# Cross-attention block written as five hand-synchronised engine programs: folded weights, split float32r matmuls and a software pipeline over pairs of samples

A Trainium2 kernel in raw Bass, reviewed for correctness before it was run.

## The reference

~~~python
import numpy as np
import jax
import jax.numpy as jnp
def _softmax(x, axis=-1):
    return jax.nn.softmax(x, axis=axis)
def _gelu(x):
    return jax.nn.gelu(x, approximate=True)
def _silu(x):
    return jax.nn.silu(x)
def _sigmoid(x):
    return jax.nn.sigmoid(x)
def _layernorm(x, axis=-1, eps=1e-05):
    m = jnp.mean(x, axis=axis, keepdims=True)
    v = jnp.var(x, axis=axis, keepdims=True)
    return (x - m) / jnp.sqrt(v + eps)
def _scatter_add(tgt, idx, src, axis=0):
    return tgt.at[idx].add(src)
def _segment_sum(src, seg, n):
    return jax.ops.segment_sum(src, seg, n)
kernel_name = 'mk_xattn_seq_d1_seqx_r8_237627'
def setup_inputs(seed: int=0):
    np.random.seed(seed)
    _w = jnp.asarray
    def _rec_inputs():
        import jax
        import jax.numpy as jnp
        _rk = jax.random.key(seed)
        x = -0.0002928 + 1 * jax.random.normal(jax.random.fold_in(_rk, 1), (64, 64, 256), jnp.float32)
        _lenS = 64 - jax.random.randint(jax.random.fold_in(_rk, 7), (64,), 0, max(1, 64 // 4) + 1, jnp.int32)
        _lenS2 = 64 - jax.random.randint(jax.random.fold_in(_rk, 8), (64,), 0, max(1, 64 // 4) + 1, jnp.int32)
        _ctx_2048P = jax.random.normal(jax.random.fold_in(_rk, 11), (64, 16, 256), jnp.float32)
        _ctx_2048c = jax.random.dirichlet(jax.random.fold_in(_rk, 511), 0.3 * jnp.ones((16,), jnp.float32), (64, 64))
        _ctx_2048t = jnp.einsum('bsk,bkd->bsd', _ctx_2048c, _ctx_2048P)
        _ctx_2048t = _ctx_2048t * jax.lax.rsqrt(jnp.mean(jnp.square(_ctx_2048t)) + 1e-12) * 0.953939
        ctx_2048 = -1.39393e-06 + 0.999914 * (_ctx_2048t + 0.3 * jax.random.normal(jax.random.fold_in(_rk, 611), (64, 64, 256), jnp.float32))
        return (x, ctx_2048)
    x, ctx_2048 = _rec_inputs()
    def _L0_xattn_setup():
        import jax, jax.numpy as jnp
        import numpy as np
        N, C, S, S2, H, CTX = (4, 64, 256, 256, 8, 64)
        EPS = 1e-05
        key = jax.random.key(seed)
        ks = jax.random.split(key, 6)
        sd = lambda fan: 1.0 / np.sqrt(fan)
        return {'input': jax.random.normal(ks[0], (N, C, S), jnp.float32), 'context': jax.random.normal(ks[1], (N, CTX, S2), jnp.float32), 'gamma': jnp.ones((C,), jnp.float32), 'beta': jnp.zeros((C,), jnp.float32), 'Wq': jax.random.normal(ks[2], (C * H, C), jnp.float32) * sd(C), 'bq': jnp.zeros((C * H,), jnp.float32), 'Wkv': jax.random.normal(ks[3], (C * H * 2, CTX), jnp.float32) * sd(CTX), 'bkv': jnp.zeros((C * H * 2,), jnp.float32), 'Wo': jax.random.normal(ks[4], (C, C * H), jnp.float32) * sd(C * H), 'bo': jnp.zeros((C,), jnp.float32)}
    _L0_xattn_all = _L0_xattn_setup()
    _L0_xattn_in = {k: v for k, v in _L0_xattn_all.items() if k in ('gamma', 'beta', 'Wq', 'bq', 'Wkv', 'bkv', 'Wo', 'bo')}
    del _L0_xattn_all
    return {'x': x, 'ctx_2048': ctx_2048, 'L0_xattn_gamma': _L0_xattn_in['gamma'], 'L0_xattn_beta': _L0_xattn_in['beta'], 'L0_xattn_Wq': _L0_xattn_in['Wq'], 'L0_xattn_bq': _L0_xattn_in['bq'], 'L0_xattn_Wkv': _L0_xattn_in['Wkv'], 'L0_xattn_bkv': _L0_xattn_in['bkv'], 'L0_xattn_Wo': _L0_xattn_in['Wo'], 'L0_xattn_bo': _L0_xattn_in['bo']}
def reference(x, ctx_2048, L0_xattn_gamma, L0_xattn_beta, L0_xattn_Wq, L0_xattn_bq, L0_xattn_Wkv, L0_xattn_bkv, L0_xattn_Wo, L0_xattn_bo):
    import jax
    import jax.numpy as jnp
    def _L0_xattn_ref(input, context, gamma, beta, Wq, bq, Wkv, bkv, Wo, bo):
        import jax, jax.numpy as jnp
        import numpy as np
        N, C, S, S2, H, CTX = (4, 64, 256, 256, 8, 64)
        EPS = 1e-05
        n, c, s = input.shape
        h = H
        mu = jnp.mean(input, axis=(1, 2), keepdims=True)
        var = jnp.var(input, axis=(1, 2), keepdims=True)
        xn = (input - mu) * jax.lax.rsqrt(var + EPS)
        xn = xn * gamma[None, :, None] + beta[None, :, None]
        q = jnp.einsum('oc,ncs->nos', Wq, xn) + bq[None, :, None]
        kv = jnp.einsum('od,nds->nos', Wkv, context) + bkv[None, :, None]
        q = q.reshape(n, h, c, s).transpose(0, 1, 3, 2)
        kv = kv.reshape(n, 2 * h, c, -1).transpose(0, 1, 3, 2)
        k, v = (kv[:, :h], kv[:, h:])
        scale = c ** (-0.25)
        att = jax.nn.softmax(jnp.einsum('nhqc,nhkc->nhqk', q * scale, k * scale), axis=-1)
        y = jnp.einsum('nhqk,nhkc->nhqc', att, v)
        y = y.transpose(0, 1, 3, 2).reshape(n, h * c, s)
        out = jnp.einsum('co,nos->ncs', Wo, y) + bo[None, :, None]
        return input + out
    x = _L0_xattn_ref(x, ctx_2048, L0_xattn_gamma, L0_xattn_beta, L0_xattn_Wq, L0_xattn_bq, L0_xattn_Wkv, L0_xattn_bkv, L0_xattn_Wo, L0_xattn_bo)
    return x
_drawn_inputs = setup_inputs
def setup_inputs(seed=0):
    import zlib
    import numpy as np
    out = dict(_drawn_inputs(seed))
    spreads = {'L0_xattn_gamma': (1.0, 0.2),
     'L0_xattn_beta': (0.0, 0.1),
     'L0_xattn_bq': (0.0, 0.1),
     'L0_xattn_bkv': (0.0, 0.1),
     'L0_xattn_bo': (0.0, 0.1)}
    factors = {}
    for name, (base, spread) in spreads.items():
        noise = np.random.default_rng([zlib.crc32(name.encode()), seed]).standard_normal(out[name].shape)
        drawn = base * np.exp(spread * noise) if base else spread * noise
        out[name] = jnp.asarray(drawn.astype(out[name].dtype))
    for name, factor in factors.items():
        out[name] = (out[name] * factor).astype(out[name].dtype)
    return out
~~~

## The kernel

A first version; none has passed the check yet.

The kernel folds Wq with Wk and Wo with Wv once, so each head needs one projection of the normalised input, one score product against the context and one product of probabilities with the context. Float32r operands are kept as a rounded part stacked on its remainder, and a straight and a crossed matmul together recover close to fp32 accuracy. Samples go through in pairs of 16 units. PE, ACT, DVE and Pool each run the same step list at fixed offsets, ordered only by counting semaphores, with the steady state in a hardware loop.

~~~python
from contextlib import ExitStack
import concourse.bass as bass
from concourse import mybir
F32 = mybir.dt.float32
F32R = mybir.dt.float32r
ALU = mybir.AluOpType
ACT = mybir.ActivationFunctionType
AX = mybir.AxisListType
B, C, S = 64, 64, 256
K, CK = 256, 64
H = 8
EPS = 1e-5
SCALE = float(C) ** -0.5
PS = 2
NPAIR = B // PS
UNITS = PS * H
QT = S // 128
KT = K // 128
HP = H // 2
LEAD = 3
FILL_BANKS = 4
PT_BANKS = 2
PROBS = 8
PROBS_T = 8
PROJ_STEP = [6, 7, 8, 10, 11, 12, 14, 15]
MEAN_STEP, VAR_STEP = 2, 3
OUT_STEP = UNITS + 4
CTX_T_STEP = 9
DVE_EVACS = frozenset([1, 5, 9, 13])
FILLS = []
for _u in range(UNITS):
    FILLS.append(("scores", _u + LEAD))
    FILLS += [("proj", _h) for _h in range(H) if PROJ_STEP[_h] == _u]
NFILL = len(FILLS)
assert NFILL % FILL_BANKS == 0
def bank_of(kind, item):
    return FILLS.index((kind, item)) % FILL_BANKS
class Pair:
    def __init__(self, j, c):
        self.j, self.c = j, c
    def shift(self, n):
        return Pair(self.j, self.c + n)
    def exists(self):
        return not isinstance(self.j, int) or 0 <= self.c < NPAIR
    def parity(self):
        return self.c % 2
    def count(self, per_pair, k):
        return self.j * (2 * per_pair) + (per_pair * self.c + k)
    def dma_count(self, k):
        return self.j * 16 + 16 * (self.c // 2 + k)
    def rows(self):
        return self.j * (2 * PS) + PS * self.c
def of_step(pair, item):
    return (pair.shift(item // UNITS), item % UNITS)
def wait(eng, sem, value):
    if not isinstance(value, int) or value > 0:
        eng.wait_ge(sem, value)
def walk(eng, steps):
    steps(Pair(0, -1))
    steps(Pair(0, 0))
    with eng.Fori(0, (NPAIR - 2) // 2) as j:
        steps(Pair(j, 1))
        steps(Pair(j, 2))
    steps(Pair(0, NPAIR - 1))
    steps(Pair(0, NPAIR))
def build(nc, x, ctx, gamma, beta, Wq, bq, Wkv, bkv, Wo, bo, out):
    stack = ExitStack()
    with stack:
        def sb(name, shape, dt=F32):
            return stack.enter_context(nc.sbuf_tensor(name, shape, dt))
        def pb(name, shape):
            return stack.enter_context(nc.psum_tensor(name, shape, F32))
        def sem(name):
            return stack.enter_context(nc.semaphore(name))
        wq2 = sb("wq2", [128, HP, 2, C])
        wk2 = sb("wk2", [128, HP, 2, CK])
        wv = sb("wv", [128, HP, CK])
        wo = sb("wo", [C, H * C])
        bq_cols = sb("bq_cols", [128, HP, 2])
        bv_col = sb("bv_col", [128, HP])
        bo2 = sb("bo2", [128, 1])
        gamma2 = sb("gamma2", [128, 1])
        beta_col = sb("beta_col", [C, 1])
        gamma_scaled = sb("gamma_scaled", [128, 1])
        qk = sb("qk", [C, H, 2 * CK])
        qk_gamma = sb("qk_gamma", [128, H, 2 * CK])
        w_straight = sb("w_straight", [128, H, 2 * CK], F32R)
        w_crossed = sb("w_crossed", [128, H, 2 * CK], F32R)
        d_part = sb("d_part", [128, H])
        d_col = sb("d_col", [128, H])
        wo_t2 = sb("wo_t2", [128, HP, 2, C])
        u_t = sb("u_t", [128, HP, C])
        out_bias = sb("out_bias", [128, 1])
        ident = sb("ident", [128, 128])
        ones = sb("ones", [128, 128])
        minus_half = sb("minus_half", [128, PS])
        x2 = [sb(f"x2_{i}", [128, PS, S]) for i in range(2)]
        c2 = [sb(f"c2_{i}", [128, PS, K]) for i in range(2)]
        x_res = [sb(f"x_res_{i}", [128, S]) for i in range(2)]
        moments = sb("moments", [128, PS, 6])
        mean_var = sb("mean_var", [128, PS, 2])
        mean = sb("mean", [128, PS])
        centred = sb("centred", [128, PS])
        squared = sb("squared", [128, PS])
        spread = sb("spread", [128, PS])
        variance = sb("variance", [128, PS])
        rstd = sb("rstd", [128, PS])
        xhat = sb("xhat", [128, PS, S])
        x_stack = sb("x_stack", [128, PS, S], F32R)
        c_straight = [sb(f"c_straight_{i}", [128, PS, K], F32R) for i in range(2)]
        c_crossed = [sb(f"c_crossed_{i}", [128, PS, K], F32R) for i in range(2)]
        ctx_t = [sb(f"ctx_t_{i}", [128, PS, KT, CK]) for i in range(2)]
        t_stack = sb("t_stack", [128, H, PS, S], F32R)
        neg_max = sb("neg_max", [128, UNITS, QT])
        denom = sb("denom", [128, UNITS, QT])
        recip = sb("recip", [128, UNITS, QT])
        probs = sb("probs", [128, PROBS, QT, K])
        probs_t = sb("probs_t", [128, PROBS_T, KT, S])
        z = sb("z", [128, HP, PS, S])
        y = [sb(f"y_{i}", [128, S]) for i in range(2)]
        fill = [pb(f"fill_{i}", [128, 512]) for i in range(FILL_BANKS)]
        turned = [pb(f"turned_{i}", [128, 512]) for i in range(PT_BANKS)]
        z_bank = pb("z_bank", [128, 512])
        misc = pb("misc", [128, 512])
        weights_loaded = sem("weights_loaded")
        x_loaded = [sem(f"x_loaded_{i}") for i in range(2)]
        c_loaded = [sem(f"c_loaded_{i}") for i in range(2)]
        x_res_loaded = [sem(f"x_res_loaded_{i}") for i in range(2)]
        stored = [sem(f"stored_{i}") for i in range(2)]
        consts_ready = sem("consts_ready")
        w_mm = sem("w_mm")
        w_dve = sem("w_dve")
        moments_ready = sem("moments_ready")
        mean_var_ready = sem("mean_var_ready")
        mean_summed = sem("mean_summed")
        centred_ready = sem("centred_ready")
        squared_ready = sem("squared_ready")
        spread_ready = sem("spread_ready")
        var_summed = sem("var_summed")
        variance_ready = sem("variance_ready")
        rstd_ready = sem("rstd_ready")
        xhat_ready = sem("xhat_ready")
        x_hi_ready = sem("x_hi_ready")
        x_stack_ready = sem("x_stack_ready")
        c_hi_ready = sem("c_hi_ready")
        c_lo_ready = sem("c_lo_ready")
        ctx_turned = sem("ctx_turned")
        ctx_t_ready = sem("ctx_t_ready")
        projected = sem("projected")
        t_hi_ready = sem("t_hi_ready")
        t_lo_ready = sem("t_lo_ready")
        scored = sem("scored")
        max_ready = sem("max_ready")
        exp_ready = sem("exp_ready")
        recip_ready = sem("recip_ready")
        probs_ready = sem("probs_ready")
        probs_turned = sem("probs_turned")
        probs_t_act = sem("probs_t_act")
        probs_t_dve = sem("probs_t_dve")
        z_summed = sem("z_summed")
        z_ready = sem("z_ready")
        out_summed = sem("out_summed")
        y_ready = sem("y_ready")
        ACT_EVACS = [u for u in range(UNITS) if u not in DVE_EVACS]
        def probs_t_wait(eng, pair, unit):
            if unit in DVE_EVACS:
                order = sorted(DVE_EVACS)
                wait(eng, probs_t_dve, pair.count(len(order), order.index(unit) + 1))
            else:
                wait(eng, probs_t_act, pair.count(len(ACT_EVACS), ACT_EVACS.index(unit) + 1))
        N_WEIGHT_DMAS = 14
        block = stack.enter_context(nc.Block())
        @block.sync
        def _(sync):
            def load_x(pair, row):
                p = pair.parity()
                src = x[bass.ds(row, PS), :, :].rearrange("s c q -> c s q")
                for half in range(2):
                    sync.dma_start(x2[p][64 * half:64 * half + 64, :, :], src).then_inc(x_loaded[p], 16)
            def load_c(pair, row):
                p = pair.parity()
                src = ctx[bass.ds(row, PS), :, :].rearrange("s c q -> c s q")
                for half in range(2):
                    sync.dma_start(c2[p][64 * half:64 * half + 64, :, :], src).then_inc(c_loaded[p], 16)
            load_x(Pair(0, 0), 0)
            sync.wait_ge(consts_ready, 1)
            for dst, src in (
                [(wq2[:, :, i, :], Wq.rearrange("(p r) c -> r p c", r=128)) for i in range(2)]
                + [(wk2[:, :, i, :], Wkv[0:H * C, :].rearrange("(p r) c -> r p c", r=128)) for i in range(2)]
                + [(wv[:, :, :], Wkv[H * C:2 * H * C, :].rearrange("(p r) c -> r p c", r=128)),
                   (wo[:, :], Wo),
                   (bq_cols[0:64, :, 0], bq.rearrange("(p r) -> r p", r=128)[0:64, :]),
                   (bq_cols[64:128, :, 1], bq.rearrange("(p r) -> r p", r=128)[64:128, :]),
                   (bv_col[:, :], bkv[H * C:2 * H * C].rearrange("(p r) -> r p", r=128)),
                   (beta_col[:, :], beta.unsqueeze(1)),
                   (gamma2[0:64, :], gamma.unsqueeze(1)),
                   (gamma2[64:128, :], gamma.unsqueeze(1)),
                   (bo2[0:64, :], bo.unsqueeze(1)),
                   (bo2[64:128, :], bo.unsqueeze(1))]
            ):
                sync.dma_start(dst, src, allow_slow_non_contiguous=True).then_inc(weights_loaded, 16)
            load_c(Pair(0, 0), 0)
            load_x(Pair(0, 1), 2)
            load_c(Pair(0, 1), 2)
            def steps(pair):
                nxt, prev = pair.shift(2), pair.shift(-1)
                p = pair.parity()
                row, nxt_row, prev_row = (q.rows() if isinstance(q.j, int) else sync.snap(q.rows())
                                          for q in (pair, nxt, prev))
                if nxt.exists():
                    wait(sync, xhat_ready, pair.count(2, 2))
                    load_x(nxt, nxt_row)
                    wait(sync, c_lo_ready, pair.count(2, 2))
                    wait(sync, ctx_turned, pair.count(2, 2))
                    load_c(nxt, nxt_row)
                if pair.exists():
                    wait(sync, y_ready, pair.count(1, -1))
                    sync.dma_start(x_res[p][:, :], x[bass.ds(row, PS), :, :].rearrange("s c q -> (s c) q")
                                   ).then_inc(x_res_loaded[p], 16)
                if prev.exists():
                    wait(sync, y_ready, prev.count(1, 1))
                    sync.dma_start(out[bass.ds(prev_row, PS), :, :].rearrange("s c q -> (s c) q"),
                                   y[prev.parity()][:, :]).then_inc(stored[prev.parity()], 16)
            steps(Pair(0, 0))
            with sync.Fori(0, (NPAIR - 4) // 2) as j:
                steps(Pair(j, 1))
                steps(Pair(j, 2))
            for c in range(NPAIR - 3, NPAIR + 1):
                steps(Pair(0, c))
            for p in range(2):
                sync.wait_ge(stored[p], 16 * (NPAIR // 2))
        @block.tensor
        def _(pe):
            def weight_products():
                pe.wait_ge(weights_loaded, 16 * N_WEIGHT_DMAS)
                pe.wait_ge(consts_ready, 5)
                for h in range(H):
                    r = 64 * (h % 2)
                    mm = pe.matmul(fill[h % 2][:, 128 * (h // 2):128 * (h // 2) + 128],
                                   wq2[r:r + 64, h // 2, :, :], wk2[r:r + 64, h // 2, :, :],
                                   start=True, stop=True)
                mm.then_inc(w_mm, 1)
                for p in range(HP):
                    mm = pe.transpose(fill[2][:, 64 * p:64 * p + 64], wo[:, 128 * p:128 * p + 128], ident[0:64, 0:64])
                mm.then_inc(w_mm, 1)
                pe.wait_ge(w_dve, 2)
                for h in range(H):
                    pe.matmul(misc[:, h:h + 1], qk[:, h, :], beta_col[:, :], start=True, stop=True)
                for p in range(HP):
                    mm = pe.matmul(misc[:, H + 2 * p:H + 2 * p + 2], wk2[:, p, :, :], bq_cols[:, p, :],
                                   start=True, stop=True)
                mm.then_inc(w_mm, 1)
                pe.wait_ge(w_dve, 4)
                for p in range(HP):
                    for r in (0, 64):
                        mm = pe.matmul(fill[3][r:r + 64, 64 * p:64 * p + 64], wv[r:r + 64, p, :],
                                       wo_t2[r:r + 64, p, 0, :], start=True, stop=True)
                mm.then_inc(w_mm, 1)
                for p in range(HP):
                    mm = pe.matmul(z_bank[:, 0:1], wo_t2[:, p, :, :], bv_col[:, p:p + 1],
                                   start=(p == 0), stop=(p == HP - 1))
                mm.then_inc(w_mm, 1)
                pe.wait_ge(w_dve, W_DVE)
            def free_bank(pair, k):
                k -= FILL_BANKS
                if k < 0:
                    pair, k = pair.shift(-1), k + NFILL
                kind, item = FILLS[k]
                if kind == "scores":
                    owner, unit = of_step(pair, item)
                    if owner.exists():
                        wait(pe, exp_ready, owner.count(UNITS, unit + 1))
                elif pair.shift(1).exists():
                    wait(pe, t_lo_ready, pair.shift(1).count(H, item + 1))
            def scores(pair, unit, k):
                owner, v = of_step(pair, unit)
                if not owner.exists():
                    return
                h, s, p = v // PS, v % PS, owner.parity()
                if v == 0:
                    wait(pe, c_lo_ready, owner.count(2, 2))
                if s == 0:
                    wait(pe, t_lo_ready, owner.count(H, h + 1))
                free_bank(pair, k)
                bank = fill[k % FILL_BANKS]
                for qt in range(QT):
                    lhs = t_stack[:, h, s, 128 * qt:128 * qt + 128]
                    dst = bank[:, K * qt:K * qt + K]
                    pe.matmul(dst, lhs, c_straight[p][:, s, :], start=True, stop=False)
                    mm = pe.matmul(dst, lhs, c_crossed[p][:, s, :], start=False, stop=True)
                mm.then_inc(scored, 1)
            def project(pair, h, k):
                owner = pair.shift(1)
                if not owner.exists():
                    return
                if h == 0:
                    wait(pe, x_stack_ready, owner.count(1, 1))
                free_bank(pair, k)
                bank = fill[k % FILL_BANKS]
                pe.matmul(bank[:, :], w_straight[:, h, :], x_stack[:, :, :], start=True, stop=False)
                pe.matmul(bank[:, :], w_crossed[:, h, :], x_stack[:, :, :], start=False, stop=True
                          ).then_inc(projected, 1)
            def turn_probs(pair, unit):
                wait(pe, probs_ready, pair.count(UNITS, unit + 1))
                owner, v = of_step(pair, unit - PT_BANKS)
                if owner.exists():
                    probs_t_wait(pe, owner, v)
                for kt in range(KT):
                    for qt in range(QT):
                        mm = pe.transpose(turned[unit % PT_BANKS][:, S * kt + 128 * qt:S * kt + 128 * qt + 128],
                                          probs[:, unit % PROBS, qt, 128 * kt:128 * kt + 128], ident[:, :])
                mm.then_inc(probs_turned, 1)
            def times_context(pair, hp, s):
                units = [2 * PS * hp + s, 2 * PS * hp + PS + s]
                for unit in units:
                    probs_t_wait(pe, pair, unit)
                if s == 0:
                    wait(pe, z_ready, pair.count(HP, hp))
                    if hp == 0:
                        wait(pe, ctx_t_ready, pair.count(1, 1))
                for kt in range(KT):
                    for half in range(2):
                        mm = pe.matmul(z_bank[64 * half:64 * half + 64, S * s:S * s + S],
                                       ctx_t[pair.parity()][:, s, kt, :],
                                       probs_t[:, units[half] % PROBS_T, kt, :],
                                       start=(kt == 0), stop=(kt == KT - 1))
                if s == PS - 1:
                    mm.then_inc(z_summed, 1)
            def project_out(pair):
                wait(pe, z_ready, pair.count(HP, HP))
                if pair.shift(2).exists():
                    wait(pe, variance_ready, pair.shift(2).count(1, 1))
                for hp in range(HP):
                    for s in range(PS):
                        mm = pe.matmul(misc[64 * s:64 * s + 64, 0:S], u_t[:, hp, :], z[:, hp, s, :],
                                       start=(hp == 0), stop=(hp == HP - 1))
                mm.then_inc(out_summed, 1)
            def turn_context(pair):
                wait(pe, c_loaded[pair.parity()], pair.dma_count(1) * 2)
                wait(pe, y_ready, pair.count(1, -1))
                if not isinstance(pair.j, int) or pair.c < 2:
                    wait(pe, variance_ready, pair.count(1, 1))
                for s in range(PS):
                    for kt in range(KT):
                        at = 128 * (KT * s + kt)
                        mm = pe.transpose(misc[:, at:at + 128], c2[pair.parity()][:, s, 128 * kt:128 * kt + 128],
                                          ident[:, :])
                    mm.then_inc(ctx_turned, 1)
            def steps(pair):
                nxt = pair.shift(1)
                for u in range(UNITS):
                    k = FILLS.index(("scores", u + LEAD))
                    scores(pair, u + LEAD, k)
                    if nxt.exists() and u == MEAN_STEP:
                        wait(pe, mean_var_ready, nxt.count(2, 2))
                        wait(pe, ctx_t_ready, nxt.count(1, 0))
                        pe.matmul(misc[:, 0:PS], ones[:, :], mean_var[:, :, 0], start=True, stop=True
                                  ).then_inc(mean_summed, 1)
                    if nxt.exists() and u == VAR_STEP:
                        wait(pe, spread_ready, nxt.count(1, 1))
                        pe.matmul(misc[:, PS:2 * PS], ones[:, :], spread[:, :], start=True, stop=True
                                  ).then_inc(var_summed, 1)
                    if u in PROJ_STEP:
                        project(pair, PROJ_STEP.index(u), k + 1)
                    if pair.exists():
                        turn_probs(pair, u)
                    for hp in range(HP):
                        for s in range(PS):
                            ahead = 2 * PS * (hp + 1) + s - u
                            if ahead % UNITS == 0 and pair.shift(-(ahead != 0)).exists():
                                times_context(pair.shift(-(ahead != 0)), hp, s)
                    if u == OUT_STEP % UNITS and pair.shift(-1).exists():
                        project_out(pair.shift(-1))
                    if u == CTX_T_STEP and nxt.exists():
                        turn_context(nxt)
            weight_products()
            walk(pe, steps)
        @block.scalar
        def _(act):
            def copy_turned(pair, unit):
                wait(act, probs_turned, pair.count(UNITS, unit + 1))
                hp = unit // (2 * PS)
                owner, older = of_step(pair, 2 * PS * hp - PROBS_T)
                if owner.exists():
                    wait(act, z_summed, owner.count(HP, older // (2 * PS) + 1))
                act.copy(probs_t[:, unit % PROBS_T, :, :], turned[unit % PT_BANKS][:, :]
                         ).then_inc(probs_t_act, 1)
            def exponentials(pair, unit):
                bank = fill[bank_of_unit(unit)]
                wait(act, max_ready, pair.count(UNITS, unit + 1))
                wait(act, probs_turned, pair.count(UNITS, unit + 1 - PROBS))
                for qt in range(QT):
                    ins = act.activation(probs[:, unit % PROBS, qt, :], bank[:, K * qt:K * qt + K], ACT.Exp,
                                         bias=neg_max[:, unit, qt:qt + 1], accum_out=denom[:, unit, qt:qt + 1])
                ins.then_inc(exp_ready, 1)
            def t_hi(pair, h):
                wait(act, projected, pair.count(H, h + 1))
                act.activation(t_stack[:, h, :, :], fill[bank_of("proj", h)][:, :], ACT.Identity,
                               bias=d_col[:, h:h + 1]).then_inc(t_hi_ready, 1)
            def copy_z(pair, hp):
                wait(act, z_summed, pair.count(HP, hp + 1))
                if hp == 0:
                    wait(act, out_summed, pair.count(1, 0))
                act.copy(z[:, hp, :, :], z_bank[:, :]).then_inc(z_ready, 1)
            def steps(pair):
                nxt = pair.shift(1)
                for u in range(UNITS):
                    owner, v = of_step(pair, u - 1)
                    if owner.exists() and v not in DVE_EVACS:
                        copy_turned(owner, v)
                    for hp in range(HP):
                        ahead = 2 * PS * (hp + 1) + 2 - u
                        if ahead % UNITS == 0 and pair.shift(-(ahead != 0)).exists():
                            copy_z(pair.shift(-(ahead != 0)), hp)
                    owner, v = of_step(pair, u + LEAD)
                    if owner.exists():
                        exponentials(owner, v)
                    if u in PROJ_STEP and nxt.exists():
                        t_hi(nxt, PROJ_STEP.index(u))
            act.wait_ge(w_dve, W_DVE)
            walk(act, steps)
        @block.vector
        def _(dve):
            def weights():
                dve.wait_ge(weights_loaded, 16 * N_WEIGHT_DMAS)
                dve.tensor_scalar(gamma_scaled[:, :], gamma2[:, :], SCALE, None, ALU.mult).then_inc(w_dve, 1)
                dve.wait_ge(w_mm, 1)
                for i in range(2):
                    ins = dve.tensor_copy(qk[:, i::2, :], fill[i][0:64, :].rearrange("r (p c) -> r p c", p=HP))
                ins.then_inc(w_dve, 1)
                dve.wait_ge(w_mm, 2)
                for i in range(2):
                    dve.tensor_copy(wo_t2[:, :, i, :], fill[2][:, 0:256]).then_inc(w_dve, 1)
                dve.wait_ge(w_dve, 1)
                for i in range(2):
                    dve.tensor_scalar(qk_gamma[:, i::2, :], fill[i][:, :].rearrange("r (p c) -> r p c", p=HP),
                                      gamma_scaled[:, 0:1], None, ALU.mult).then_inc(w_dve, 1)
                dve.wait_ge(w_dve, 6)
                dve.tensor_copy(w_straight[:, :, :], qk_gamma[:, :, :]).then_inc(w_dve, 1)
                dve.tensor_copy(w_crossed[:, :, :], qk_gamma[:, :, :]).then_inc(w_dve, 1)
                dve.wait_ge(w_dve, 8)
                for w, r in ((w_straight, 64), (w_crossed, 0)):
                    dve.tensor_tensor(w[r:r + 64, :, :], qk_gamma[r:r + 64, :, :], w[r:r + 64, :, :].bitcast(F32),
                                      ALU.subtract).then_inc(w_dve, 1)
                dve.wait_ge(w_mm, 3)
                dve.tensor_scalar(d_part[:, :], misc[:, 0:H], SCALE, None, ALU.mult).then_inc(w_dve, 1)
                dve.wait_ge(w_dve, 11)
                dve.scalar_tensor_tensor(out=d_col[:, :], in0=misc[:, H:2 * H], scalar=SCALE, in1=d_part[:, :],
                                         op0=ALU.mult, op1=ALU.add).then_inc(w_dve, 1)
                dve.wait_ge(w_mm, 4)
                dve.tensor_copy(u_t[:, :, :], fill[3][:, 0:256]).then_inc(w_dve, 1)
                dve.wait_ge(w_mm, 5)
                dve.tensor_tensor(out_bias[:, :], z_bank[:, 0:1], bo2[:, :], ALU.add).then_inc(w_dve, 1)
            def copy_turned(pair, unit):
                wait(dve, probs_turned, pair.count(UNITS, unit + 1))
                hp = unit // (2 * PS)
                owner, older = of_step(pair, 2 * PS * hp - PROBS_T)
                if owner.exists():
                    wait(dve, z_summed, owner.count(HP, older // (2 * PS) + 1))
                dve.tensor_copy(probs_t[:, unit % PROBS_T, :, :], turned[unit % PT_BANKS][:, :]
                                ).then_inc(probs_t_dve, 1)
            def row_max(pair, unit):
                wait(dve, scored, pair.count(UNITS, unit + 1))
                dve.tensor_reduce(neg_max[:, unit, :],
                                  fill[bank_of_unit(unit)][:, :].rearrange("p (t k) -> p t k", t=QT),
                                  AX.X, ALU.max, negate=True).then_inc(max_ready, 1)
            def reciprocal(pair, unit):
                wait(dve, exp_ready, pair.count(UNITS, unit + 1))
                dve.reciprocal(recip[:, unit, :], denom[:, unit, :]).then_inc(recip_ready, 1)
            def t_lo(pair, h):
                wait(dve, t_hi_ready, pair.count(H, h + 1))
                half = t_stack[64:128, h, :, :]
                dve.scalar_tensor_tensor(out=half, in0=fill[bank_of("proj", h)][64:128, :], scalar=d_col[64:128, h:h + 1],
                                         in1=half.bitcast(F32), op0=ALU.add, op1=ALU.subtract
                                         ).then_inc(t_lo_ready, 1)
            def channel_moments(pair):
                p = pair.parity()
                wait(dve, x_loaded[p], pair.dma_count(1) * 2)
                for s in range(PS):
                    dve.bn_stats(moments[:, s, :], x2[p][:, s, :]).then_inc(moments_ready, 1)
            def channel_mean_var(pair):
                for s in range(PS):
                    dve.bn_aggr(mean_var[:, s, :], moments[:, s, :]).then_inc(mean_var_ready, 1)
            def channel_spread(pair):
                wait(dve, mean_summed, pair.count(1, 1))
                dve.tensor_copy(mean[:, :], misc[:, 0:PS]).then_inc(centred_ready, 1)
                dve.tensor_tensor(centred[:, :], mean_var[:, :, 0], misc[:, 0:PS], ALU.subtract
                                  ).then_inc(centred_ready, 1)
                wait(dve, centred_ready, pair.count(2, 2))
                dve.tensor_tensor(squared[:, :], centred[:, :], centred[:, :], ALU.mult).then_inc(squared_ready, 1)
                wait(dve, squared_ready, pair.count(1, 1))
                dve.tensor_tensor(spread[:, :], squared[:, :], mean_var[:, :, 1], ALU.add).then_inc(spread_ready, 1)
            def sample_variance(pair):
                wait(dve, var_summed, pair.count(1, 1))
                dve.tensor_scalar(variance[:, :], misc[:, PS:2 * PS], EPS, None, ALU.add).then_inc(variance_ready, 1)
            def normalise(pair):
                wait(dve, rstd_ready, pair.count(1, 1))
                wait(dve, projected, pair.count(H, 0))
                for s in range(PS):
                    dve.tensor_scalar(xhat[:, s, :], x2[pair.parity()][:, s, :], mean[:, s:s + 1], rstd[:, s:s + 1],
                                      ALU.subtract, ALU.mult).then_inc(xhat_ready, 1)
                wait(dve, xhat_ready, pair.count(2, 2))
                dve.tensor_copy(x_stack[:, :, :], xhat[:, :, :]).then_inc(x_hi_ready, 1)
            def context_hi(pair):
                p = pair.parity()
                wait(dve, c_loaded[p], pair.dma_count(1) * 2)
                dve.tensor_copy(c_straight[p][0:64, :, :], c2[p][0:64, :, :]).then_inc(c_hi_ready, 1)
                dve.tensor_copy(c_crossed[p][64:128, :, :], c2[p][64:128, :, :]).then_inc(c_hi_ready, 1)
            def copy_ctx_t(pair):
                wait(dve, ctx_turned, pair.count(2, 2))
                wait(dve, z_summed, pair.count(HP, -HP))
                dve.tensor_copy(ctx_t[pair.parity()][:, :, :, :].rearrange("p s t c -> p (s t) c"),
                                misc[:, :].rearrange("p (n c) -> p n c", c=2 * CK)[:, :, 0:CK]
                                ).then_inc(ctx_t_ready, 1)
            def result(pair):
                p = pair.parity()
                wait(dve, out_summed, pair.count(1, 1))
                wait(dve, x_res_loaded[p], pair.dma_count(1))
                wait(dve, stored[p], pair.dma_count(0))
                dve.scalar_tensor_tensor(out=y[p][:, :], in0=misc[:, 0:S], scalar=out_bias[:, 0:1], in1=x_res[p][:, :],
                                         op0=ALU.add, op1=ALU.add).then_inc(y_ready, 1)
            def steps(pair):
                nxt = pair.shift(1)
                for u in range(UNITS):
                    owner, v = of_step(pair, u - 1)
                    if owner.exists() and v in DVE_EVACS:
                        copy_turned(owner, v)
                    if nxt.exists() and u == MEAN_STEP - 1:
                        wait(dve, moments_ready, nxt.count(2, 2))
                    owner, v = of_step(pair, u + LEAD)
                    if owner.exists():
                        row_max(owner, v)
                    owner, v = of_step(pair, u + LEAD - 1)
                    if owner.exists() and not (isinstance(owner.j, int) and owner.c == 0 and v < 0):
                        reciprocal(owner, v)
                    if u in PROJ_STEP and nxt.exists():
                        t_lo(nxt, PROJ_STEP.index(u))
                    if nxt.exists():
                        if u == MEAN_STEP - 2:
                            channel_moments(nxt)
                        if u == MEAN_STEP - 1:
                            channel_mean_var(nxt)
                        if u == MEAN_STEP:
                            channel_spread(nxt)
                        if u == VAR_STEP:
                            sample_variance(nxt)
                        if u == VAR_STEP + 1:
                            normalise(nxt)
                        if u == 7:
                            context_hi(nxt)
                        if u == CTX_T_STEP + 1:
                            copy_ctx_t(nxt)
                    if u == OUT_STEP % UNITS and pair.shift(-1).exists():
                        result(pair.shift(-1))
            weights()
            walk(dve, steps)
        @block.gpsimd
        def _(pool):
            pool.memset(bq_cols[:, :, :], 0.0).then_inc(consts_ready, 1)
            pool.memset(ident[:, :], 0.0).then_inc(consts_ready, 1)
            pool.memset(ones[:, :], 1.0 / 128).then_inc(consts_ready, 1)
            pool.memset(minus_half[:, :], -0.5).then_inc(consts_ready, 1)
            pool.wait_ge(consts_ready, 4)
            pool.affine_select(out=ident[:, :], in_=ident[:, :], compare_op=ALU.not_equal, fill=1.0, base=0,
                               pattern=[[-1, 128]], channel_multiplier=1).then_inc(consts_ready, 1)
            def divide(pair, unit):
                wait(pool, recip_ready, pair.count(UNITS, unit + 1))
                p = probs[:, unit % PROBS, :, :]
                pool.tensor_tensor(p, p, recip[:, unit, :].unsqueeze(2).broadcast_to([128, QT, K]), ALU.mult
                                   ).then_inc(probs_ready, 1)
            def inverse_root(pair):
                wait(pool, variance_ready, pair.count(1, 1))
                pool.tensor_tensor(rstd[:, :], variance[:, :], minus_half[:, :], ALU.pow).then_inc(rstd_ready, 1)
            def x_lo(pair):
                wait(pool, x_hi_ready, pair.count(1, 1))
                half = x_stack[64:128, :, :]
                pool.tensor_tensor(half, xhat[64:128, :, :], half.bitcast(F32), ALU.subtract).then_inc(x_stack_ready, 1)
            def context_lo(pair):
                p = pair.parity()
                wait(pool, c_hi_ready, pair.count(2, 2))
                pool.tensor_tensor(c_straight[p][64:128, :, :], c2[p][64:128, :, :],
                                   c_crossed[p][64:128, :, :].bitcast(F32), ALU.subtract).then_inc(c_lo_ready, 1)
                wait(pool, c_lo_ready, pair.count(2, 1))
                pool.tensor_tensor(c_crossed[p][0:64, :, :], c2[p][0:64, :, :],
                                   c_straight[p][0:64, :, :].bitcast(F32), ALU.subtract).then_inc(c_lo_ready, 1)
            def steps(pair):
                nxt = pair.shift(1)
                for u in range(UNITS):
                    owner, v = of_step(pair, u + LEAD - 1)
                    if owner.exists():
                        divide(owner, v)
                    if nxt.exists():
                        if u == VAR_STEP:
                            inverse_root(nxt)
                        if u in (VAR_STEP + 1, 8) and owner.exists():
                            wait(pool, probs_ready, owner.count(UNITS, v + 1))
                        if u == VAR_STEP + 1:
                            x_lo(nxt)
                            wait(pool, x_stack_ready, nxt.count(1, 1))
                        if u == 8:
                            context_lo(nxt)
                            wait(pool, c_lo_ready, nxt.count(2, 2))
            walk(pool, steps)
W_DVE = 14
def bank_of_unit(unit):
    return bank_of("scores", unit if unit >= LEAD else unit + UNITS)
_INS = ["x", "ctx_2048", "L0_xattn_gamma", "L0_xattn_beta", "L0_xattn_Wq", "L0_xattn_bq", "L0_xattn_Wkv",
        "L0_xattn_bkv", "L0_xattn_Wo", "L0_xattn_bo"]
def kernel(**inputs):
    import numpy as np
    import concourse.bacc as bacc
    from concourse.bass_utils import run_bass_kernel_spmd
    nc = bacc.Bacc("TRN2", target_bir_lowering=False, num_devices=1)
    arrays, args = {}, []
    for name in _INS:
        a = np.ascontiguousarray(inputs[name])
        arrays[f"in_{name}"] = a
        args.append(nc.dram_tensor(f"in_{name}", a.shape, mybir.dt.from_np(a.dtype), kind="ExternalInput").ap())
    args.append(nc.dram_tensor("out", (B, C, S), F32, kind="ExternalOutput").ap())
    build(nc, *args)
    r = run_bass_kernel_spmd(nc, [arrays], core_ids=[0])
    return r.results[0]["out"]
~~~

## The check

The check is the build for the chip, then a run in the instruction-level simulator with its race detector on. The run must end, and the outputs must be finite and agree with the reference within bounds. The ways it can end:

A. it passes
B. a data race: two accesses to the same memory (SBUF, PSUM or DRAM) that nothing orders, a PSUM bank conflict among them
C. a semaphore race: a wait that different increments can meet, or an increment or clear that is not ordered with a wait and can change what the wait sees
D. deadlock or hang: instructions wait on each other for ever, whether the build finds the cycle, the simulator stops, or the run times out
E. NaN or inf turns up in an output or on the way
F. wrong values: finite, but they differ from the reference by more than the check allows
G. a read of memory that was never written or still holds another tile's data, or an access out of bounds
H. the build refuses the kernel: no space, an operand or instruction that the hardware rules do not allow, or a check of the builder such as low-precision accumulation
I. the chip stops the program with an error

## The review, before the run

**Fill banks.** `FILLS` has 24 entries over 4 banks, and `free_bank` waits for the occupant four entries earlier. The steady state is complete: S13 waits for P1's `t_lo_ready`, P7 waits for S16's `exp_ready`. The edges skip waits for absent occupants.
- Pair -1: S16 reuses P2's bank with no direct wait. P5 has already waited for `t_lo_ready` ≥ 4, which covers P2.
- Pair 31: S13 reuses S8's bank because P1 is absent. PE has already passed `turn_probs(9)`, so exp 9 and therefore exp 8 are done.

DVE and ACT never read one bank together: `max_ready` and `t_hi_ready` order them.

**misc bank.** Order is mean, variance, output projection, then context transposes.
- Mean waits for `ctx_t_ready`; the variance matmul waits for `spread_ready`.
- `project_out` waits for `variance_ready`; `turn_context` waits for `y_ready`.
- For `project_out(30)` no variance wait exists. `times_context(31, 0, 0)` precedes it at u=4 and waits for `ctx_t_ready`.
- For `project_out(31)`, result(30) is ordered through later `recip_ready` and `probs_ready`.

**z_bank, turned, probs, probs_t.** Each but `probs`, which Pool divides in place before PE reads it, has one reader engine per use. `z_ready` count(HP, hp), `probs_t_wait` at unit-2, `probs_turned` at unit-8 and `z_summed` at hp-2 match the slot arithmetic. `probs_t_act` and `probs_t_dve` are separate semaphores, so no count mixes engines.

**Single buffers.**
- `t_stack[h]`: the last score of head h is issued at u=2h-2, and the new projection at 6, 7, 8, 10, 11, 12, 14, 15, always later.
- `x_stack` waits for `projected`; `z` waits for `out_summed`.
- `mean_var`, `spread`, `variance` and `rstd` are closed by the PE and Pool round trips.

**DMA counts.**
- `x_loaded` and `c_loaded` gain 32 per pair of a parity, and `dma_count(1) * 2` asks for that total.
- The next load on the same semaphore is issued only after `xhat_ready`, or after `c_lo_ready` and `ctx_turned`.
- `weights_loaded` waits for 14 × 16, with 14 DMAs listed.
- The final wait is 16 × 16 per parity, matching 16 stores each.

**Setup counts.** `w_dve` runs 1, 2, 4, 6, 8, 10, 11, 12, 13, 14, equal to `W_DVE`. `w_mm` reaches 5. `bq_cols` is zeroed before its DMA by `sync.wait_ge(consts_ready, 1)`.

**Deadlock.** At step u PE needs ACT, DVE and Pool results from earlier steps only, apart from the chain mean_var (DVE u=1), mean (PE 2), spread (DVE 2), variance (PE and DVE 3), rstd (Pool 3), normalise (DVE 4), x_lo (Pool 4), P0 (PE 6). `row_max` stands before `t_lo` in DVE, and ACT runs exp before `t_hi`. No cycle was found, and the prologue and epilogue guards agree between engines.

**Same-engine read after write.** Moments, centred, squared, xhat, qk_gamma, w_straight, w_crossed and d_part all have waits. `d_col` and `out_bias` are covered through ACT and PE.

**PSUM accumulation.** Interleaved groups in z_bank and misc lie in disjoint quadrants. Other groups close before the next start in their bank, as the Trainium skill's PSUM page requires.

**Numerics.** Key bias drops out of softmax, and value bias becomes Wo·bv. Scale is C^-0.5. Straight plus crossed gives all four partial products. Variance is the mean of within-channel variance plus squared centred mean. Every buffer read is written first.

**Space.** About 110 KiB per partition, all 8 PSUM banks, about 43 semaphores.

**Least trusted.** Builder rules: operands of unequal rank but equal size (`wo_t2[:, :, i, :]` from `fill[2][:, 0:256]`, and `bank[:, :]` against 3-D `x_stack`), Pool `ALU.pow` in `tensor_tensor`, float32r output from Pool, and many register-valued waits. Next is reliance on in-order completion where only the last of several instructions increments. The code alone does not settle these builder rules, but nothing in it visibly breaks one.

A 57%, B 9%, C 4%, D 5%, E 2%, F 5%, G 2%, H 15%, I 1%

Forecast: A

## The result

The version passed the check.

## Why

The build, the simulator run with its race detector and the value comparison all accepted this version. No other version and no run with a part left out is shown, so the reasons below come from the code. Every slip named is not run.

**Score and projection banks.** `FILLS` holds 24 entries over four banks, so a bank's last occupant is four entries back, and `k -= FILL_BANKS` finds it. A score bank is freed by `exp_ready`, a projection bank by `t_lo_ready`. At the pipeline's ends some occupants are absent and the wait is skipped. In the step for pair -1, P2 and then unit 16 use bank 3, and the S14 between them is absent. P5 (k=18) waits for P3's `t_lo_ready`, value 4, before unit 16 (k=19) is issued, so P2 is already drained. Waiting on `t_hi_ready` instead would let PE overwrite the bank while DVE still formed the remainder.

**`t_stack`, one copy.** No wait guards its reuse directly; the step numbers do. Head h is last scored at u=2h-2, that is -2, 0, 2, 4, 6, 8, 10, 12. `PROJ_STEP` projects the next pair at 6, 7, 8, 10, 11, 12, 14, 15. ACT waits for `projected`, which PE raises after those scores. Moving head 7 before step 12 would let ACT replace an operand still to be read.

**Context operands.** `context_hi` waits only for `c_loaded`. In the same DVE step, `row_max` has already waited for `scored` of unit 10 of the current pair. All scores of the pair before it, the last readers of that parity's buffer, are therefore complete. With a single buffer, units 11 to 15 of the current pair would still need the old contents.

**`misc`.** Within one step PE writes mean (u=2), variance (3), output (4) and context transposes (9). The guards are `wait(pe, ctx_t_ready, nxt.count(1, 0))`, `spread_ready`, `variance_ready` and `y_ready`. At pair 31 `project_out(30)` has no variance wait, but `times_context(31, 0, 0)` stands before it and waits for `ctx_t_ready` ≥ 32.

**Accumulation.** The open groups interleave over `hp` in `misc[64 * s:64 * s + 64, 0:S]` and over `kt` in the two halves of `z_bank`. Each keeps to its own quadrants. Putting two open groups side by side in the same quadrants would let the second start clear the first one's written-bits and lose a partial sum.

**Counts.** Each x or context load raises its semaphore by 32, matched by `pair.dma_count(1) * 2`. `w_dve` reaches 14 = `W_DVE`. ACT and DVE copies of `probs_t` use separate semaphores, so neither can satisfy the other's wait.

**Numbers.** `w_straight` holds high over low and `w_crossed` low over high; the context pair is built alike. The two matmuls give all four partial products. The key bias adds a constant per query row and drops out of the softmax. The value bias becomes Wo·bv in `out_bias`.

The evidence does not give the margin to the bounds, or say whether the split into two parts was needed to meet them. It also does not show which transitive orderings the race detector depended on.

## On a chip

No chip run is shown. The Trainium skill's PSUM page says that two engines meeting in one bank and quadrant make the run finish with an error status and usually corrupt data; the waits in the code keep engines apart by bank, but this was tested only in the simulator. Nothing shown settles speed or the chip's own float32r rounding.

## The review in hindsight

The forecast was right. The deciding step was following skipped waits to another ordering: "P5 has already waited for `t_lo_ready` ≥ 4, which covers P2", and at pair 31 "PE has already passed `turn_probs(9)`". Checking only the steady state would have left those ends open. The setup count, "equal to `W_DVE`", and the 43 semaphores also agree with the code.

There are gaps. Two more skipped waits go unnamed: at pair -1, P6 reuses P1's bank, and at pair 31, S14 reuses S6's bank; the same two orderings cover them. The review also never treats reuse of `c_straight` and `c_crossed`, although `context_hi` has no wait on PE. Its safety rests on `row_max` waits that stand earlier on DVE, which is as indirect as the `t_stack` argument and deserved the same count. "Every buffer read is written first" is likewise stated without a trace.

Its largest failing chance, 15% for the build, was put on operands of unequal rank, `ALU.pow` on Pool and register-valued waits. The build accepted all of these. Keeping them at moderate weight was fair, since the printed code cannot settle them.

## What to carry to other kernels

When a wait is conditional on a neighbour that exists, count the first and last trips separately and find which earlier wait on the same engine covers the skipped one. For a buffer reused with no wait of its own, list the step of its last read and of its next write, then name the semaphore that carries the order between the engines. Where accumulation groups in one PSUM bank are open together and each begins with `start=True`, check that they lie in different quadrants; the Trainium skill's PSUM page says that otherwise the second start clears the first group's written-bits.
